# A change to a kernel

A Trainium2 kernel in raw Bass. Each change is traced through the code before it is run; then its result is given, and at the end why.

## The inputs

From the reference program:

~~~python
kernel_name = 'mk_perceiver_d2_seqx_r8_c82c2b'
~~~

The reference program's inputs, by name, type and shape:

~~~text
x: float32 [128, 32, 128]
ctx_768: float32 [128, 257, 96]
L0_xattn_Wq: float32 [128, 1024]
L0_xattn_Wk: float32 [96, 1024]
L0_xattn_Wv: float32 [96, 1024]
L0_xattn_Wo: float32 [1024, 128]
L0_xattn_bo: float32 [128]
L0_attn_Wq: float32 [128, 16, 64]
L0_attn_Wk: float32 [128, 16, 64]
L0_attn_Wv: float32 [128, 16, 64]
L0_attn_Wo: float32 [16, 64, 128]
L0_attn_proj: float32 [64, 64]
L0_attn_W1: float32 [128, 512]
L0_attn_b1: float32 [512]
L0_attn_W2: float32 [512, 128]
L0_attn_b2: float32 [128]
L0_attn_ln1_g: float32 [128]
L0_attn_ln1_b: float32 [128]
L0_attn_ln2_g: float32 [128]
L0_attn_ln2_b: float32 [128]
L0_ffn_gate_w: float32 [8, 128]
L0_ffn_w1: float32 [8, 128, 128]
L0_ffn_b1: float32 [8, 128]
L0_ffn_w2: float32 [8, 128, 128]
L0_ffn_b2: float32 [8, 128]
L0_ffn_w3: float32 [8, 128, 128]
L0_ffn_b3: float32 [8, 128]
L0_ffn_sw1: float32 [256, 128]
L0_ffn_sw2: float32 [256, 128]
L0_ffn_sw3: float32 [128, 256]
L1_xattn_q_w: float32 [128, 128]
L1_xattn_q_b: float32 [128]
L1_xattn_kv_w: float32 [96, 256]
L1_xattn_kv_b: float32 [256]
L1_xattn_proj_w: float32 [128, 128]
L1_xattn_proj_b: float32 [128]
L1_attn_Wq: float32 [128, 128]
L1_attn_Wk: float32 [128, 128]
L1_attn_Wv: float32 [128, 128]
L1_attn_Wo: float32 [128, 128]
L1_attn_bo: float32 [128]
L1_ffn_gate_w: float32 [32, 128]
L1_ffn_expert_gate: float32 [32, 64, 128]
L1_ffn_expert_up: float32 [32, 64, 128]
L1_ffn_expert_down: float32 [32, 128, 64]
L1_ffn_shared_gate_w: float32 [64, 128]
L1_ffn_shared_up_w: float32 [64, 128]
L1_ffn_shared_down_w: float32 [128, 64]
~~~

## The kernel

This version passes the check below. Parts that the changes do not touch are left out, as marked.

~~~python
from contextlib import ExitStack
import numpy as np
import concourse.bass as bass
from concourse import mybir
F32 = mybir.dt.float32
F32R = mybir.dt.float32r
ACT = mybir.ActivationFunctionType
ALU = mybir.AluOpType
AX = mybir.AxisListType
B, N, D = 128, 32, 128
P = 128
T = B * N // P
# ... lines 13 to 17 left out
NQ = 3
# ... lines 19 to 39 left out
class Core:
    def __init__(self, nc, ctx):
# ... lines 42 to 50 left out
        self.ident = sb("ident", [P, P])
        self.sems = []
        self.ps = ctx.enter_context(nc.psum_tensor("ps", [P, 8, 512], F32))
# ... lines 54 to 95 left out
def stage_xattn(nc, k, w, ctx_q, ctx_k, ctx_l, last_mask, scratch, next_loads, x_dram, ident):
    name = "l0"
    with ExitStack() as ctx:
# ... lines 99 to 105 left out
        ps = k.ps
# ... lines 107 to 128 left out
        S_B, T_B, A_B, O_B, X_AT = 0, 4, 6, 7, NQ * P
# ... lines 130 to 133 left out
        out_mm, x_ok, steps, last_ok = sem("out_mm"), sem("x_ok"), sem("steps"), sem("last_ok")
# ... lines 135 to 138 left out
        block = ctx.enter_context(nc.Block())
# ... lines 140 to 148 left out
        def _(sp):
# ... lines 150 to 162 left out
            sp.dma_start(k.ident[:, :], ident).then_inc(w_in, 16)
# ... lines 164 to 191 left out
        def _(pe):
            def turn_x(t):
                pe.wait_ge(xn_ok, t + 1)
                nc.tensor.transpose(ps[:, O_B, X_AT:X_AT + P], xn[:, :], k.ident[:, :]).then_inc(xt_mm, 1)
# ... lines 196 to 219 left out
            def make_chunks():
# ... lines 221 to 223 left out
                for h in range(H):
                    c, q, i, r = h // 2, 64 * (h % 2), h % HG, N * (h // HG)
                    for n in range(NQ):
                        bank = T_B + 2 * (i % 2) + n // 2
                        at_n = (2 * (n % 2) + i // 2) * D
                        last_i = nc.tensor.matmul(ps[r:r + N, bank, at_n:at_n + D], wvT[q:q + 64, c, N * n:N * n + N],
# ... lines 230 to 240 left out
            def sum_heads(n, j, t):
                if n == 0:
                    pe.wait_ge(o_sb, 4 * t + 5)
                    pe.wait_ge(x_ok, t + 1)
# ... lines 245 to 253 left out
            def turn_probs(t, b, has_query):
# ... lines 255 to 258 left out
                for kt in range(2):
                    for hg in range(HG):
                        last_i = nc.tensor.transpose(ps[:, T_B + kt, hg * P:hg * P + P],
                                                     probs[:, b, hg, kt * P:kt * P + P], k.ident[:, :])
                    last_i.then_inc(t_mm, 1)
            def weigh_ctx(v, b, j):
# ... lines 265 to 267 left out
                for c in range(NQ):
                    for kt in range(2):
                        at_k = (b * 2 + kt) * C + N * c
                        for hg in range(HG):
                            last_i = nc.tensor.matmul(ps[N * hg:N * hg + N, O_B, c * P:c * P + P],
# ... lines 273 to 330 left out
        def _(dve):
            def turned(t):
                dve.wait_ge(xt_mm, t + 1)
                nc.vector.tensor_copy(xnT[:, :], ps[:, O_B, X_AT:X_AT + P]).then_inc(xt_sb, 1)
            def moved(v, b, j):
                dve.wait_ge(o_mm, v + 1)
                nc.vector.tensor_copy(oT[:, j, :, b, :], ps[:, O_B, 0:NQ * P].rearrange("c (h n) -> c h n", n=N)
# ... lines 338 to 355 left out
            def residual(t):
                dve.wait_ge(out_mm, t + 1)
                add_to_x_and_count(nc, k, chain, t, ps[:, A_B, 0:D], bo[:, :]).then_inc(x_ok, 1)
# ... lines 359 to 388 left out
            dve.sem_inc(x_ok, 1)
# ... lines 390 to 468 left out
        def _(pool):
            def normal(u, b, j):
                pool.wait_ge(rd_ok, u + 1)
                pr = probs[:, b, :, 0:NK - 1]
                nc.gpsimd.tensor_tensor(pr, pr, rden[:, b, :, None].to_broadcast([P, HG, NK - 1]),
                                        ALU.mult).then_inc(norm_ok, 1)
                nc.gpsimd.tensor_tensor(last_p[:, j, HG * b:HG * b + HG], probs[:, b, :, NK - 1], rden[:, b, :],
                                        ALU.mult).then_inc(lp_ok, 1)
            def spread_last(t, j):
                pool.wait_ge(lt_ok, t + 1)
                nc.gpsimd.tensor_tensor(last_bd[:, j, :, :], last_pT[:, None, :].to_broadcast([P, SEQ, N]),
                                        last_m[:, :, None].to_broadcast([P, SEQ, N]), ALU.mult).then_inc(last_ok, 1)
            def tile(t, j, fills, first=False, x_after=True, last=False):
                for b in range(SEQ):
                    normal(4 * t + b, b, j)
                    if b == 0 and not first:
                        spread_last(t - 1, 1 - j)
            nc.gpsimd.memset(last_w[:, :, :], 0.0).then_inc(cleared, 1)
            pool.wait_ge(m_in, 16)
            pool.wait_ge(lp_set, 1)
            tiles(pool, tile)
            spread_last(T - 1, (T - 1) % 2)
def stage_heads(nc, k, w, ctx_t, ctx_l, last_mask, scratch, next_loads):
    name = "l1"
    with ExitStack() as ctx:
        sb = lambda n, s: ctx.enter_context(nc.sbuf_tensor(f"{name}_{n}", s, F32))
        sem = lambda n: k.sem(f"{name}_{n}")
        ps = k.ps
# ... lines 497 to 514 left out
            def _(sp):
                for dst, src in loads:
                    sp.dma_start(dst[:], src).then_inc(w_in, 16)
                sp.wait_ge(w_in, 16 * len(loads))
            @block.vector
            def _(dve):
                dve.wait_ge(w_in, 16 * len(loads))
                nc.vector.tensor_tensor(wohm[:, :, :], wo[:, None, :].to_broadcast([P, H, D]),
                                        hm[:, :, None].to_broadcast([P, H, D]), ALU.mult).then_inc(masked, 1)
                nc.vector.tensor_tensor(wom[:, :, :], wo[:, None, :].to_broadcast([P, HG, D]),
                                        hm4[:, :, None].to_broadcast([P, HG, D]), ALU.mult)
                nc.vector.tensor_scalar(qbs[:, :], qb[:, :], scale, None, ALU.mult)
            @block.tensor
            def _(pe):
                pe.wait_ge(w_in, 16 * len(loads))
                nc.tensor.matmul(ps[:, 0, 0:B], va[:, :], ctxl[:, :], start=True, stop=True).then_inc(made, 1)
                nc.tensor.matmul(ps[:, 1, 0:B], ka[:, :], ctxl[:, :], start=True, stop=True).then_inc(made, 1)
                pe.wait_ge(masked, 1)
                pe.wait_ge(v_ok, 1)
                for g in range(4):
                    nc.tensor.matmul(ps[:, 4 + g, :], vlast[:, :], wohm[:, HG * g:HG * g + HG, :],
                                     start=True, stop=True).then_inc(made, 1)
            @block.scalar
            def _(act):
                act.wait_ge(made, 1)
                nc.scalar.copy(vlast[:, :], ps[:, 0, 0:B]).then_inc(v_ok, 1)
                act.wait_ge(made, 2)
                nc.scalar.copy(klast[:, :], ps[:, 1, 0:B])
                for g in range(4):
                    act.wait_ge(made, 3 + g)
                    nc.scalar.copy(W[:, HG * g:HG * g + HG, :], ps[:, 4 + g, :].rearrange("p (c n) -> p c n", c=HG))
# ... lines 546 to 560 left out
        S_B, T_B, KV_B, O_B = 0, 4, 6, 7
        X_AT, Q_AT, OUT_AT = 0, P, 2 * P
# ... lines 563 to 567 left out
        lt_ok, last_ok, out_mm, x_ok = sem("lt_ok"), sem("last_ok"), sem("out_mm"), sem("x_ok")
# ... lines 569 to 571 left out
        block = ctx.enter_context(nc.Block())
# ... lines 573 to 581 left out
        def _(sp):
            def load(t, j):
                sp.dma_start(ctxT[0:C, j, :], ctx_t[bass.ds(t, 1), :, :].rearrange(
                    "t c n -> c (t n)")).then_inc(ctx_in[j], 16)
            load(0, 0)
            sp.dma_start(last_m[:, :], last_mask).then_inc(m_in, 16)
            sp.dma_start(scratch, W[:, :, :].rearrange("p h d -> p (h d)")).then_inc(w_out, 16)
            load(1, 1)
            sp.wait_ge(cleared, 1)
            sp.dma_start(last_w[SEQ * HG:SEQ * HG + 1, :, :], w["bo"]).then_inc(lw_in, 16)
            sp.wait_ge(w_out, 16)
            for h4 in range(HG):
                for b in range(SEQ):
                    row = N * h4 + HG * b
                    sp.dma_start(last_w[row:row + HG, :, :],
                                 scratch.rearrange("(t b) (g h d) -> b h g t d", b=SEQ, g=HG, h=HG)[b, h4]
                                 ).then_inc(lw_in, 16)
            for dst, src in next_loads:
                sp.dma_start(dst[:], src).then_inc(next_in, 16)
            with sp.Fori(1, T // 2) as i:
                for j in range(2):
                    sp.wait_ge(kv_mm, 4 * (2 * i + j) - 4)
                    load(2 * i + j, j)
            sp.wait_ge(next_in, 16 * len(next_loads))
        @block.tensor
        def _(pe):
            def turn_x(t):
                pe.wait_ge(xn_ok, t + 1)
                nc.tensor.transpose(ps[:, T_B, X_AT:X_AT + P], xn[:, :], k.ident[:, :]).then_inc(xt_mm, 1)
# ... lines 611 to 628 left out
            def turn_probs(v, b):
                pe.wait_ge(norm_ok, v + 1)
                for kt in range(2):
                    for hg in range(HG):
                        last_i = nc.tensor.transpose(ps[:, T_B + kt, hg * P:hg * P + P],
                                                     probs[:, b, hg, kt * P:kt * P + P], k.ident[:, :])
                    last_i.then_inc(t_mm, 1)
            def values(v, b, j, o_free=True):
                if o_free:
                    pe.wait_ge(o_sb, v)
                for kt in range(2):
                    for hg in range(HG):
                        at_v = V_AT + kt * P + N * hg
                        last_i = nc.tensor.matmul(ps[N * hg:N * hg + N, O_B, 0:P], kv[:, j, b, at_v:at_v + N],
# ... lines 643 to 654 left out
            def tile(t, j, fills, first=False, x_after=True, last=False):
                for b in range(SEQ):
# ... lines 657 to 681 left out
                    if b == 3 and not first:
                        pe.wait_ge(x_ok, t)
# ... lines 684 to 708 left out
        def _(dve):
# ... lines 710 to 724 left out
            def residual(t):
                dve.wait_ge(out_mm, t + 1)
                xt = at(k.x, t)
                nc.vector.tensor_tensor(xt, ps[:, T_B, OUT_AT:OUT_AT + D], xt, ALU.add).then_inc(x_ok, 1)
            def count(t):
                dve.wait_ge(x_ok, t + 1)
# ... lines 731 to 762 left out
        def _(act):
# ... lines 764 to 783 left out
            def store_o(v, b, j):
                act.wait_ge(o_mm, v + 1)
                nc.scalar.copy(oT[:, j, :, b, :], ps[:, O_B, 0:P].rearrange("p (h n) -> p h n", h=HG)).then_inc(o_sb, 1)
# ... lines 787 to 861 left out
def stage_performer(nc, k, bufs):
    dn = float(DH0) ** -0.25
    with ExitStack() as ctx:
        sb = lambda n, s: ctx.enter_context(nc.sbuf_tensor(f"enc_{n}", s, F32))
        ps = k.ps
# ... lines 867 to 870 left out
        with ExitStack() as att:
# ... lines 872 to 904 left out
            X_B, PAIRS = 6, (0, 4, 2)
# ... lines 906 to 925 left out
            def _(pe):
# ... lines 927 to 933 left out
                def turn_in(g):
# ... lines 935 to 937 left out
                    for n in range(4):
                        last = nc.tensor.transpose(ps[:, X_B + g % 2, n * P:n * P + P], xn4[:, g % 2, n, :], k.ident[:, :])
# ... lines 940 to 952 left out
                def largest_row():
                    pe.wait_ge(fin, 1)
                    nc.tensor.transpose(ps[0:1, X_B, 0:P], rowmax[:, :], k.ident[:, :]).then_inc(made, 1)
# ... lines 956 to 964 left out
                def turn(pair, src, sem):
                    for c in range(8):
                        last = nc.tensor.transpose(ps[:, pair + c // 4, (c % 4) * P:(c % 4) * P + P],
                                                   src[:, c * P:c * P + P], k.ident[:, :])
# ... lines 969 to 1188 left out
            def _(pool):
                def step(t, j, has):
                    if has(1):
                        if has(-1):
                            pool.wait_ge(v_mm, t)
                        nc.gpsimd.tensor_copy(xt[:, 1 - j, :, :], xs[:, bass.ds(t + 1, 1), :, :].rearrange(
                            "p t m q -> p (t m) q")).then_inc(xt_ok, 1)
                def halve(g):
                    pool.wait_ge(xf_ok, g + 1)
                    x4 = four(xf[:, g % 2, :])
                    nc.gpsimd.tensor_copy(group_of(0, g), x4).then_inc(xh_ok, 1)
                    pool.wait_ge(xh_ok, g + 1)
                    nc.gpsimd.tensor_tensor(group_of(1, g), x4, group_of(0, g).bitcast(F32), ALU.subtract).then_inc(xl_ok, 1)
                def halve_weights(n, w, src):
                    nc.gpsimd.tensor_copy(wide[:, 2 * w, :], src[:, :]).then_inc(halves, 1)
                    pool.wait_ge(halves, 2 * n + 1)
                    nc.gpsimd.tensor_tensor(wide[:, 2 * w + 1, :], src[:, :], wide[:, 2 * w, :].bitcast(F32),
                                            ALU.subtract).then_inc(halves, 1)
                for g in range(NG):
                    halve(g)
                    if 1 < g < 5:
                        halve_weights(g - 2, *((W_Q, bufs["wq"]), (W_K, bufs["wk"]), (W_V, bufs["wv"]))[g - 2])
                run(pool, step)
        with ExitStack() as net:
# ... lines 1213 to 1225 left out
            T_B, U_B, Y_B = 0, 2, 6
# ... lines 1227 to 1232 left out
            def _(pe):
                def turn(g, j):
                    pe.wait_ge(n_ok, PART * g + PART)
                    for n in range(PART):
                        last = nc.tensor.transpose(ps[:, T_B + j, n * P:n * P + P], n4[:, j, n, :], k.ident[:, :])
# ... lines 1238 to 1335 left out
            def _(act):
                rstd_act(nc, k, act, ln)
                def turned(g, j):
                    act.wait_ge(tr_mm, g + 1)
                    nc.scalar.copy(nT[:, j, :], ps[:, T_B + j, :]).then_inc(tr_ok, 1)
                def below(g, c):
                    if NF * g + c > 1:
                        act.wait_ge(m_ok, NF * g + c - 1)
                    act.wait_ge(up_mm, NF * g + c + 1)
                    nc.scalar.activation(low[:, c % 2, :], ps[:, U_B + c, :], ACT.Relu, bias=down_bias[:, c:c + 1],
                                         scale=-1.0).then_inc(low_ok, 1)
                def expo(g, c, reused):
                    act.wait_ge(low_ok, NF * g + c + 1)
                    if reused:
                        act.wait_ge(h_ok, NF * g + c - 1)
                    nc.scalar.activation(m[:, c % 2, :], low[:, c % 2, :], ACT.Exp, scale=-1.0).then_inc(m_ok, 1)
                def step(g, j, has):
                    if has(0):
                        for c in (0, 1):
                            below(g, c)
                        for c in (0, 1):
                            expo(g, c, has(-1))
                    if has(1):
                        turned(g + 1, 1 - j)
                    if has(0):
                        for c in (2, 3):
                            below(g, c)
                        for c in (2, 3):
                            expo(g, c, True)
                turned(0, 0)
                act.wait_ge(sum_ok, 3)
                groups(step)
            @block.gpsimd
            def _(pool):
                wide = [P, PART, D]
                def step(g, j, has):
                    if has(0):
                        pool.wait_ge(n_ok, PART * g + PART)
                        r, xs = part_of(res, g), part_of(k.x, g)
                        nc.gpsimd.tensor_tensor(r, n4[:, j, :, :], rows[:, 0:1, :].to_broadcast(wide),
                                                ALU.mult).then_inc(base_ok, 1)
                        pool.wait_ge(base_ok, 2 * g + 1)
                        pool.wait_ge(sum_ok, 5)
                        nc.gpsimd.tensor_tensor(r, r, row[:, None, :].to_broadcast(wide), ALU.add).then_inc(base_ok, 1)
                        nc.gpsimd.tensor_tensor(xs, xs, rows[:, 4:5, :].to_broadcast(wide), ALU.add)
                groups(step)
        with ExitStack() as end:
            sem = lambda n: k.sem(f"fin_{n}")
            PART = 4
            NG = T // PART
            n4 = end.enter_context(nc.sbuf_tensor("fin_n4", [P, 2, PART, D], F32))
# ... lines 1387 to 1392 stand in the diff
                act.wait_ge(sh_ok, 1)
                for g in range(NG):
                    if g > 1:
                        act.wait_ge(x_ok, g - 1)
                    for n in range(PART):
                        t = PART * g + n
                        last = nc.scalar.activation(n4[:, g % 2, n, :], res[:, t, :], ACT.Identity, bias=shift[:, t:t + 1],
                                                    scale=k.rstd[:, t:t + 1])
                    last.then_inc(n_ok, 1)
            @block.gpsimd
            def _(pool):
                for g in range(NG):
                    pool.wait_ge(n_ok, g + 1)
                    n = n4[:, g % 2, :, :]
                    nc.gpsimd.tensor_tensor(n, n, rows[:, 3:4, :].to_broadcast([P, PART, D]), ALU.mult).then_inc(g_ok, 1)
            @block.vector
            def _(dve):
                rstd_dve(nc, k, dve, ln, EPS_ENC)
                nc.vector.scalar_tensor_tensor(shift[:, :], k.mean[:, :], -1.0, k.rstd[:, :], ALU.mult,
                                               ALU.mult).then_inc(sh_ok, 1)
                for g in range(NG):
                    dve.wait_ge(g_ok, g + 1)
                    xs = k.x[:, PART * g:PART * g + PART, :]
                    nc.vector.tensor_tensor(xs, n4[:, g % 2, :, :], xs, ALU.add).then_inc(x_ok, 1)
                    dve.wait_ge(x_ok, g + 1)
# ... lines 1418 to 1423 stand in the diff
    nc.vector.tensor_tensor(gt, other, mine, ALU.is_gt)
    nc.vector.tensor_tensor(eq, other, mine, ALU.is_equal).then_inc(count, 1)
    dve.wait_ge(count, base + 1)
    nc.vector.tensor_tensor(eq, eq, lower[:, None, :, :].to_broadcast(shape), ALU.mult).then_inc(count, 1)
    dve.wait_ge(count, base + 2)
    nc.vector.tensor_tensor(gt, gt, eq, ALU.add).then_inc(count, 1)
    dve.wait_ge(count, base + 3)
    nc.vector.tensor_reduce(mask, gt, AX.X, ALU.add).then_inc(count, 1)
    dve.wait_ge(count, base + 4)
    nc.vector.tensor_scalar(mask, mask, float(keep), None, ALU.is_lt).then_inc(count, 1)
    dve.wait_ge(count, base + 5)
def router_logits(nc, k, ctx, name, gate, gate_in, n_experts, logits, sb, sem):
    xn, xnT = sb("xn_r", [P, 2, D]), sb("xnT_r", [P, 2, P])
    xn_ok, xt_mm, xt_sb, lg_mm = sem("xn_ok_r"), sem("xt_mm_r"), sem("xt_sb_r"), sem("lg_mm")
    ps = k.ps
    def tensor(pe):
        pe.sem_inc(xt_mm, 2)
        pe.sem_inc(lg_mm, 2)
        with pe.Fori(0, T // 2) as i:
            for j in range(2):
                pe.wait_ge(xn_ok, 2 * i + j + 1)
                nc.tensor.transpose(ps[:, j, 0:P], xn[:, j, :], k.ident[:, :]).then_inc(xt_mm, 1)
            for j in range(2):
                pe.wait_ge(xt_sb, 2 * i + j + 1)
                nc.tensor.matmul(logits[:, bass.ds((2 * i + j) * n_experts, n_experts)], xnT[:, j, :], gate,
                                 start=True, stop=True).then_inc(lg_mm, 1)
    def vector(dve):
        with dve.Fori(0, T // 2) as i:
            for j in range(2):
                dve.wait_ge(xt_mm, 2 * i + j + 1)
                normalise(nc, k, xn[:, j, :], 2 * i + j).then_inc(xn_ok, 1)
    def scalar(act):
        with act.Fori(0, T // 2) as i:
            for j in range(2):
                act.wait_ge(xt_mm, 2 * i + j + 3)
                act.wait_ge(lg_mm, 2 * i + j + 1)
                nc.scalar.copy(xnT[:, j, :], ps[:, j, 0:P]).then_inc(xt_sb, 1)
    return tensor, vector, scalar, lg_mm
def stage_moe0(nc, k, w):
    ED, NG, G4 = E0 * D, T // 4, 4 * E0
    with ExitStack() as ctx:
        sb = lambda n, s: ctx.enter_context(nc.sbuf_tensor(f"m0_{n}", s, F32))
        sbr = lambda n, s: ctx.enter_context(nc.sbuf_tensor(f"m0_{n}", s, F32R))
        sem = lambda n: k.sem(f"m0_{n}")
        ps = k.ps
# ... lines 1469 to 1491 left out
        (xt_ok, rt_ok, h1_mm, up_mm, x3_mm, h_ok, ht_mm, ht_ok, sa_ok, sh_ok, zo_mm, x_ok, g3_ok, x2_mm, pr_ok, half_ok,
         quarter_ok, y_ok, sum_ok) = [sem(n) for n in (
             "xt_ok rt_ok h1_mm up_mm x3_mm h_ok ht_mm ht_ok sa_ok sh_ok zo_mm x_ok g3_ok x2_mm pr_ok half_ok "
             "quarter_ok y_ok sum_ok").split()]
        H1, X3, HT, UP, ZO = 0, 2, 4, 6, 7
        X_B, L_B, R_B = 0, 2, 4
# ... lines 1498 to 1500 left out
        both = lambda pair: ps[:, pair:pair + 2, :].rearrange("p a b -> p (a b)")
# ... lines 1502 to 1506 left out
        block = ctx.enter_context(nc.Block())
# ... lines 1508 to 1516 left out
        def _(sp):
            sp.dma_start(gate[:, :], w["gate"]).then_inc(g_in, 16)
            sp.dma_start(lower[:, :, :], w["lower"]).then_inc(g_in, 16)
            for dst, src in loads:
                sp.dma_start(dst[:], src).then_inc(w_in, 16)
            sp.wait_ge(g_in, 32)
            sp.wait_ge(w_in, LOADED)
        @block.tensor
        def _(pe):
# ... lines 1526 to 1530 left out
                last.then_inc(lg_mm, 1)
            def wide_up(pair, n, j, s):
                for c in range(2):
                    out = ps[:, pair + c, :]
                    at_c = slice(512 * c, 512 * c + 512)
                    nc.tensor.matmul(out, rt[:, j, :], bias[:, 2 * n, at_c], start=True, stop=False)
                    nc.tensor.matmul(out, xt[:, j, 0, :], wide[:, 2 * n, at_c], start=False, stop=False)
                    nc.tensor.matmul(out, xt[:, j, 0, :], wide[:, 2 * n + 1, at_c], start=False, stop=False)
                    nc.tensor.matmul(out, xt[:, j, 1, :], wide[:, 2 * n, at_c], start=False, stop=True).then_inc(s, 1)
            def shared_up(t):
                for c in range(4):
                    last = nc.tensor.matmul(ps[:, UP, c * P:c * P + P], sw12[:, c * P:c * P + P], at(xf, t),
                                            start=True, stop=True)
                last.then_inc(up_mm, 1)
            def step(t, i, g, first=False, left=None):
                j, nxt = i % 2, left != 0
                if not first:
                    pe.wait_ge(pr_ok, t)
                pe.wait_ge(h_ok, t + 1)
                for e in range(E0):
                    last = nc.tensor.transpose(ps[:, HT + e // 4, (e % 4) * P:(e % 4) * P + P],
                                               z[:, e * P:e * P + P], k.ident[:, :])
                last.then_inc(ht_mm, 1)
                pe.wait_ge(sh_ok, t + 1)
                if not first:
                    pe.wait_ge(x_ok, t)
                for c in range(2):
                    last = nc.tensor.matmul(ps[:, ZO, 0:D], sh[:, c * P:c * P + P], sw3[:, c, :],
                                            start=c == 0, stop=c == 1)
                last.then_inc(zo_mm, 1)
                if nxt:
                    pe.wait_ge(xt_ok, t + 2)
                    pe.wait_ge(rt_ok, t + 2)
                    wide_up(H1, 0, 1 - j, h1_mm)
                    shared_up(t + 1)
                pe.wait_ge(ht_ok, t + 1)
                for c in range(2):
                    nc.tensor.matmul(ps[:, HT + c, :], ones[:, :], bias[:, 1, 512 * c:512 * c + 512], start=True, stop=False)
                    for e in range(4 * c, 4 * c + 4):
                        last = nc.tensor.matmul(ps[:, HT + c, (e % 4) * P:(e % 4) * P + P], hT[:, e * P:e * P + P],
                                                w2[:, e * D:e * D + D], start=False, stop=e % 4 == 3)
                last.then_inc(x2_mm, 1)
# ... lines 1573 to 1580 stand in the diff
                pe.wait_ge(xa_ok, g + 1)
                for n in range(4):
                    last = nc.tensor.transpose(ps[:, X_B + g % 2, n * P:n * P + P], xn4[:, g % 2, n, :], k.ident[:, :])
                last.then_inc(xt_mm, 1)
# ... lines 1585 to 1590 stand in the diff
                last = nc.tensor.transpose(ps[:, R_B + g // 4, (g % 4) * P:(g % 4) * P + P],
                                           rp[:, g, :, :].rearrange("p a b -> p (a b)"), k.ident[:, :])
                if g % 4 == 3:
                    last.then_inc(rp_mm, 1)
            pe.wait_ge(w_in, LOADED)
            pe.wait_ge(xf_ok, NG)
            pe.wait_ge(rp_ok, 2)
            shared_up(0)
            pe.wait_ge(wl_ok, 2)
            pe.wait_ge(bl_ok, 3)
            pe.wait_ge(ones_ok, 1)
            pe.wait_ge(xt_ok, 1)
            pe.wait_ge(rt_ok, 1)
            wide_up(H1, 0, 0, h1_mm)
            pe.wait_ge(gain_ok, 1)
            wide_up(X3, 1, 0, x3_mm)
            groups(pe, step)
        @block.scalar
        def _(act):
            def normal(g):
                if g > 1:
                    act.wait_ge(xt_mm, g - 1)
                for n in (2, 3):
                    t = 4 * g + n
                    last = nc.scalar.activation(xn4[:, g % 2, n, :], k.x[:, t, :], ACT.Identity, bias=shift[:, t:t + 1],
                                                scale=k.rstd[:, t:t + 1])
                last.then_inc(xa_ok, 1)
            def turned(g):
                act.wait_ge(xt_mm, g + 1)
                nc.scalar.copy(xf[:, 4 * g:4 * g + 4, :], four(X_B + g % 2)).then_inc(xf_ok, 1)
            def silus(t):
                act.wait_ge(up_mm, t + 1)
                nc.scalar.activation(sa[:, :], ps[:, UP, 0:2 * P], ACT.Silu).then_inc(sa_ok, 1)
                for e in range(E0):
                    if e % 4 == 0:
                        act.wait_ge(h1_mm, 2 * t + e // 4 + 1)
                    last = nc.scalar.activation(z[:, e * P:e * P + P], ps[:, H1 + e // 4, (e % 4) * P:(e % 4) * P + P],
                                                ACT.Silu, scale=at(score, t)[:, e:e + 1])
                last.then_inc(h_ok, 1)
            def step(t, i, g, first=False, left=None):
                act.wait_ge(ht_mm, t + 1)
                nc.scalar.copy(hT[:, :], both(HT)).then_inc(ht_ok, 1)
# ... lines 1633 to 1655 left out
        def _(dve):
# ... lines 1657 to 1698 left out
            def step(t, i, g, first=False, left=None):
# ... lines 1700 to 1703 left out
                nc.vector.tensor_tensor(at(k.x, t), ps[:, ZO, 0:D], at(k.x, t), ALU.add).then_inc(x_ok, 1)
# ... lines 1705 to 1775 left out
        def _(pool):
# ... lines 1777 to 1785 left out
            def summed(t):
# ... lines 1787 to 1793 left out
                pool.wait_ge(x_ok, t + 1)
# ... lines 1795 to 1833 left out
def stage_alibi(nc, k, bufs, moe, next_loads):
    with ExitStack() as ctx:
        sb = lambda n, s: ctx.enter_context(nc.sbuf_tensor(f"al_{n}", s, F32))
        sem = lambda n: k.sem(f"al_{n}")
        ps = k.ps
# ... lines 1839 to 1853 left out
        (ln, set_ok, xn_ok, xt_mm, xt_sb, kq_mm, kq_ok, v_mm, v_ok, kbd_ok, bo_ok, s_mm, mx_ok, sub_ok, exp_ok, pt_ok,
         o_mm, rec_ok, o_ok, at_mm, at_ok, wo_mm, x_ok) = [sem(n) for n in (
             "ln set_ok xn_ok xt_mm xt_sb kq_mm kq_ok v_mm v_ok kbd_ok bo_ok s_mm mx_ok sub_ok exp_ok pt_ok "
             "o_mm rec_ok o_ok at_mm at_ok wo_mm x_ok").split()]
        S_B, KQ_B, V_B, O_B, X_B = 0, 4, 5, 6, 7
# ... lines 1859 to 1861 left out
        block = ctx.enter_context(nc.Block())
# ... lines 1863 to 1874 left out
            for t in range(T - 4, T + 1):
                step(t, t % 2, within(t))
        def part(n):
            return n // 2, slice(HALF * (n % 2), HALF * (n % 2) + HALF)
        @block.sync
        def _(sp):
            for dst, src in next_loads:
                sp.dma_start(dst[:], src).then_inc(next_in, 16)
            sp.wait_ge(next_in, 16 * len(next_loads))
        @block.tensor
        def _(pe):
            def scores(t):
                pe.wait_ge(sub_ok, t + 1)
                pe.nop(nofuse=True)
                for hg in range(HG):
                    r = N * hg
                    for b in range(SEQ):
                        nc.tensor.matmul(ps[N * b:N * b + N, S_B + hg, 0:HG * N], k.ident[r:r + N, r:r + N],
                                         alibi[r:r + N, HG * hg:HG * hg + HG, :], start=True, stop=False)
                pe.wait_ge(kbd_ok, t + 1)
                pe.nop(nofuse=True)
                for hg in range(HG):
                    r = N * hg
                    for b in range(SEQ):
                        last = nc.tensor.matmul(ps[N * b:N * b + N, S_B + hg, 0:HG * N], kq[r:r + N, 1, N * b:N * b + N],
                                                kbd[r:r + N, b, :, :], start=False, stop=True)
                last.then_inc(s_mm, 1)
            def keys_queries(t, j):
                pe.wait_ge(xt_sb, t + 1)
                nc.tensor.matmul(ps[:, KQ_B, 0:P], wk[:, :], xnT[:, j, :], start=True, stop=True)
                nc.tensor.matmul(ps[:, KQ_B, P:2 * P], wqs[:, :], xnT[:, j, :], start=True, stop=True).then_inc(kq_mm, 1)
            def value(t, j):
                pe.wait_ge(v_ok, t + 1)
                nc.tensor.matmul(ps[:, V_B, 0:P], xnT[:, j, :], wv[:, :], start=True, stop=True).then_inc(v_mm, 1)
            def values(t, j):
                pe.wait_ge(pt_ok, t + 1)
                pe.wait_ge(v_ok, t + 2)
                pe.nop(nofuse=True)
                for h in range(H):
                    for b in range(SEQ):
                        r = N * b
                        last = nc.tensor.matmul(ps[r:r + N, O_B, DA * h:DA * h + DA], pT[r:r + N, j, h, :],
                                                va[r:r + N, j, h, :], start=True, stop=True)
                last.then_inc(o_mm, 1)
            def step(t, j, has):
                if has(1):
                    scores(t + 1)
                if has(-1):
                    pe.wait_ge(o_ok, t)
                    pe.wait_ge(x_ok, t)
                    nc.tensor.transpose(ps[:, X_B, A_AT:A_AT + P], o[:, :, :].rearrange("p h d -> p (h d)"),
                                        k.ident[:, :]).then_inc(at_mm, 1)
                if has(3):
                    pe.wait_ge(xn_ok, t + 4)
# ... lines 1929 to 1934 stand in the diff
                    if has(3):
                        pe.wait_ge(xt_sb, t + 4)
                    nc.tensor.matmul(ps[:, X_B, W_AT:W_AT + D], aT[:, :], wo[:, :], start=True, stop=True).then_inc(wo_mm, 1)
                if has(0):
                    values(t, j)
            pe.wait_ge(set_ok, 3)
            run(pe, step)
        @block.scalar
        def _(act):
            def normal(t):
                nc.scalar.activation(xn[:, :], at(k.x, t), ACT.Identity, bias=shift[:, bass.ds(t, 1)],
                                     scale=k.rstd[:, bass.ds(t, 1)]).then_inc(xn_ok, 1)
            def step(t, j, has):
                if has(3):
                    act.wait_ge(xt_mm, t + 4)
                if has(-1):
                    act.wait_ge(at_mm, t)
                    nc.scalar.copy(aT[:, :], ps[:, X_B, A_AT:A_AT + P]).then_inc(at_ok, 1)
                if has(3):
                    nc.scalar.copy(xnT[:, 1 - j, :], ps[:, X_B, 0:P]).then_inc(xt_sb, 1)
                if has(1):
                    act.wait_ge(v_mm, t + 2)
                    nc.scalar.copy(va[:, 1 - j, :, 0:DH1],
                                   ps[:, V_B, 0:P].rearrange("p (h d) -> p h d", h=H)).then_inc(v_ok, 1)
                if has(2):
                    act.wait_ge(kq_mm, t + 3)
                    nc.scalar.copy(kq[:, :, :], ps[:, KQ_B, 0:2 * P].rearrange("p (a q) -> p a q", a=2)).then_inc(kq_ok, 1)
                if has(1):
                    act.wait_ge(sub_ok, t + 3)
                    nc.scalar.activation(e[:, :, :], e[:, :, :], ACT.Exp).then_inc(exp_ok, 1)
                if has(4):
                    normal(t + 4)
                if not has(4) and has(0):
                    m, cols = part(t + 4 - T)
                    if t == T - 4:
                        act.wait_ge(next_in, 16 * len(next_loads))
                    nc.scalar.copy(wide[:, 2 * m, cols], raw[m][:, cols]).then_inc(wh_ok, 1)
            act.sem_inc(v_ok, 1)
            rstd_act(nc, k, act, ln)
            act.wait_ge(set_ok, 3)
            normal(0)
            run(act, step)
        @block.vector
        def _(dve):
# ... lines 1979 to 1991 left out
            def residual(t):
# ... lines 1993 to 1995 left out
                nc.vector.tensor_tensor(xt, ps[:, X_B, W_AT:W_AT + D], xt, ALU.add).then_inc(x_ok, 1)
# ... lines 1997 to 2000 left out
            def count(t):
                dve.wait_ge(x_ok, t + 2)
                nc.vector.nop(nofuse=True)
                nc.vector.bn_stats(at(k.stats, t), at(k.x, t))
            def divide(t):
                dve.wait_ge(o_mm, t + 1)
                src = ps[:, O_B, 0:H * DA].rearrange("p (h d) -> p h d", h=H)
# ... lines 2008 to 2023 left out
            dve.sem_inc(x_ok, 1)
            run(dve, step)
        @block.gpsimd
        def _(pool):
            def step(t, j, has):
                if has(2):
                    pool.wait_ge(kq_ok, t + 3)
                    shape = [P, SEQ, HG, N]
                    nc.gpsimd.tensor_tensor(kbd[:, :, :, :], kq[:, 0, :].rearrange("p (b n) -> p b n", b=SEQ)[
                        :, :, None, :].to_broadcast(shape), hm4[:, None, :, None].to_broadcast(shape),
                        ALU.mult).then_inc(kbd_ok, 1)
                    xt = at(k.x, t + 2)
                    nc.gpsimd.tensor_tensor(xt, xt, bo[:, :], ALU.add).then_inc(bo_ok, 1)
                if not has(4) and has(0):
                    m, cols = part(t + 4 - T)
                    pool.wait_ge(wh_ok, t + 5 - T)
                    nc.gpsimd.tensor_tensor(wide[:, 2 * m + 1, cols], raw[m][:, cols], wide[:, 2 * m, cols].bitcast(F32),
                                            ALU.subtract)
            run(pool, step)
def stage_moe1(nc, k, bufs):
    UNITS, START = [8, 8, 6, 6, 5], [0, 8, 16, 22, 28]
    NU, NX, NG = len(UNITS), E1 + 1, 8
# ... lines 2046 to 2048 left out
    with ExitStack() as ctx:
# ... lines 2050 to 2052 left out
        ps = k.ps
# ... lines 2054 to 2067 left out
        (xt_ok, gu_mm, sg_ok, hh_raw, hh_ok, tr_mm, tr_ok, dn_mm, cb_ok, x_ok) = [sem(n) for n in (
            "xt_ok gu_mm sg_ok hh_raw hh_ok tr_mm tr_ok dn_mm cb_ok x_ok").split()]
        G_B, T_B, ACC = 0, 4, 6
        X_B, L_B = 0, 2
# ... lines 2072 to 2074 left out
        block = ctx.enter_context(nc.Block())
        @block.tensor
        def _(pe):
# ... lines 2078 to 2080 left out
                    t = 4 * g + n
                    at_t = (t % 16) * E1
                    last = nc.tensor.matmul(ps[:, L_B + t // 16, at_t:at_t + E1], xf4[:, g % 2, n, :], gate[:, :],
                                            start=True, stop=True)
                last.then_inc(lg_mm, 1)
            def gates(g, j):
                n, c = UNITS[g] * I1, START[g] * I1
                b = G_B + 2 * ((NU * j + g) % 2)
                for half in range(2):
                    last = product(nc, ps[:, b + half, 0:n], [xt[:, j, m, :] for m in range(2)],
                                   [wide[:, 2 * half + m, c:c + n] for m in range(2)])
                last.then_inc(gu_mm, 1)
            def chunks(g):
                return [(c, min(P, (UNITS[g] - 2 * c) * I1)) for c in range((UNITS[g] + 1) // 2)]
            def turn_h(g, j, v):
                par = (NU * j + g) % 2
                pe.wait_ge(hh_ok, v + 1)
                for c, n in chunks(g):
                    if n < P:
                        nc.tensor.nop(nofuse=True)
                    last = nc.tensor.transpose(ps[0:n, T_B + par, c * P:c * P + P], hh[:, par, c * P:c * P + n],
                                               k.ident[:, :])
                last.then_inc(tr_mm, 1)
            def down(g, j, v):
                par = (NU * j + g) % 2
                pe.wait_ge(tr_ok, v + 1)
                for c, n in chunks(g):
                    last = nc.tensor.matmul(ps[:, ACC, 0:D], hT[0:n, par, c * P:c * P + P], wd[0:n, START[g] // 2 + c, :],
                                            start=g == 0 and c == 0, stop=n < P)
                last.then_inc(dn_mm, 1)
            def tile(t, j, first=False, last=False):
                for g in range(NU):
                    v = NU * t + g
                    if g < NU - 1:
                        gates(g + 1, j)
                    elif not last:
                        pe.wait_ge(xt_ok, t + 2)
                        gates(0, 1 - j)
                    if g > 0:
                        if g == 1 and not first:
                            pe.wait_ge(x_ok, t)
                        down(g - 1, j, v - 1)
# ... lines 2123 to 2129 stand in the diff
                pe.wait_ge(xa_ok, g + 1)
                for n in range(4):
                    last = nc.tensor.transpose(ps[:, X_B + g % 2, n * P:n * P + P], xn4[:, g % 2, n, :], k.ident[:, :])
                last.then_inc(xt_mm, 1)
                if g:
                    route(g - 1)
            route(NG - 1)
            pe.wait_ge(xt_ok, 1)
            pe.wait_ge(xf_ok, NG)
            gates(0, 0)
            pe.wait_ge(sg_sc, 2)
            tile(0, 0, first=True)
            with pe.Fori(0, T // 2 - 1) as i:
                tile(2 * i + 1, 1)
                tile(2 * i + 2, 0)
            tile(T - 1, 1, last=True)
            down(NU - 1, 1, NU * T - 1)
        @block.scalar
        def _(act):
            def normal(g):
                if g > 1:
                    act.wait_ge(xt_mm, g - 1)
                for n in (2, 3):
                    t = 4 * g + n
                    last = nc.scalar.activation(xn4[:, g % 2, n, :], k.x[:, t, :], ACT.Identity, bias=shift[:, t:t + 1],
                                                scale=k.rstd[:, t:t + 1])
                last.then_inc(xa_ok, 1)
            def turned(g):
                act.wait_ge(xt_mm, g + 1)
                if g > 1:
                    act.wait_ge(xl_ok, g - 1)
                    act.wait_ge(lg_mm, g - 1)
                nc.scalar.copy(xf4[:, g % 2, :, :], four(X_B + g % 2)).then_inc(xf_ok, 1)
            def sigmoids(half):
                act.wait_ge(lg_mm, 4 * half + 4)
                nc.scalar.activation(sc[:, 16 * half:16 * half + 16, :].rearrange("p t e -> p (t e)"), logits[:, half, :],
                                     ACT.Sigmoid).then_inc(sg_sc, 1)
            def silu(g, j, v):
                par, n = (NU * j + g) % 2, UNITS[g] * I1
                act.wait_ge(gu_mm, v + 1)
                nc.scalar.activation(sg[:, par, 0:n], ps[:, G_B + 2 * par, 0:n], ACT.Silu).then_inc(sg_ok, 1)
            def moved(g, j, v):
# ... lines 2172 to 2201 left out
        def _(dve):
# ... lines 2203 to 2305 left out
            def out(t):
                dve.wait_ge(dn_mm, NU * t + NU)
                nc.vector.tensor_tensor(at(k.x, t), ps[:, ACC, 0:D], at(k.x, t), ALU.add).then_inc(x_ok, 1)
# ... lines 2309 to 2360 left out
        def _(pool):
            def high(g):
                pool.wait_ge(xf_ok, g + 1)
                nc.gpsimd.tensor_copy(group(0, g), xf4[:, g % 2, :, :]).then_inc(xh_ok, 1)
            def tile_in(t, j):
                nc.gpsimd.tensor_copy(xt[:, j, :, :], xs[:, bass.ds(t, 1), :, :].rearrange(
                    "p t m q -> p (t m) q")).then_inc(xt_ok, 1)
            def weigh(g, j, v):
                par, n = (NU * j + g) % 2, UNITS[g]
                pool.wait_ge(hh_raw, v + 1)
                h = hh[:, par, 0:n * I1].rearrange("p (e i) -> p e i", e=n)
                nc.gpsimd.tensor_tensor(h, h, comb_t[:, j, START[g]:START[g] + n, None].to_broadcast([P, n, I1]),
                                        ALU.mult).then_inc(hh_ok, 1)
            def tile(t, j, first=False, last=False):
                for g in range(NU):
                    weigh(g, j, NU * t + g)
                    if g == 1 and not last:
                        if not first:
                            pool.wait_ge(gu_mm, NU * t)
                        tile_in(t + 1, 1 - j)
            for g in range(NG):
                high(g)
            pool.wait_ge(xl_ok, NG)
            tile_in(0, 0)
            tile(0, 0, first=True)
            with pool.Fori(0, T // 2 - 1) as i:
                tile(2 * i + 1, 1)
                tile(2 * i + 2, 0)
            tile(T - 1, 1, last=True)
# ... lines 2390 to 2392 left out
        block = ctx.enter_context(nc.Block())
        @block.sync
        def _(sp):
            sp.dma_start(out_dram.rearrange("(t p) d -> p t d", p=P), k.x[:, :, :]).then_inc(stored, 16)
            sp.wait_ge(stored, 16)
def program(nc, d, out, scratch):
    with ExitStack() as ctx:
        k = Core(nc, ctx)
        with ExitStack() as layer0:
            enc, enc_loads = performer_weights(nc, layer0, {n[2:]: a for n, a in d.items() if n.startswith("e_")})
            stage_xattn(nc, k, {n[3:]: a for n, a in d.items() if n.startswith("a0_")},
                        d["ctx_q"], d["ctx_k"], d["ctx_l"], d["last_mask"], scratch, enc_loads, d["x"], d["ident"])
# ... lines 2405 to 2415 left out
def layout(v):
# ... lines 2417 to 2428 left out
    d = {"x": x, "ident": np.eye(P, dtype=f), "ctx_t": ctx_t, "ctx_q": ctx_q, "ctx_k": ctx_k, "ctx_l": ctx_l,
# ... lines 2430 to 2478 left out
    both = lambda e, sh: np.concatenate([np.asarray(v[e]).reshape(E1 * I1, D), np.asarray(v[sh])]).T
# ... lines 2480 to 2499 left out
~~~

## The check

Each version is built for the chip and then run in the instruction-level simulator with its race detector on. The run must end, and the outputs must be finite and agree with the reference within bounds. A version can fail by a data race, a semaphore race, a deadlock, NaN or inf, wrong values, a read of memory that it has not written, or a refusal by the build. The simulator fills memory that was never written with NaN and refuses most reads of bytes that still belong to an earlier tile. The race detector takes semaphore waits and drains, with what follows from them, as order. Queue order serves between TensorE's matmuls and transposes, except in the row-tile case below; on another engine it does not order a compute instruction's write after an earlier compute instruction's read, whatever the distance. It also counts as data races, when nothing orders them, two engines on one PSUM bank and 32-partition quadrant, reads included; two matmuls from different row tiles of one tiling mode into one bank and quadrant; and two Pool instructions in which different Q7 cores both read or both write the same 16 partitions, the cores being counted from each operand's start partition. A wait on an engine's compute instruction covers its earlier compute instructions. Most reads of SBUF or PSUM bytes last written under another tensor's name are refused, padding included.

## Change 1, to the kernel above

~~~diff
--- before.py
+++ after.py
@@ -1387,6 +1387,10 @@
             shift = end.enter_context(nc.sbuf_tensor("fin_shift", [P, T], F32))
             ln, sh_ok, n_ok, g_ok, x_ok = sem("ln"), sem("sh_ok"), sem("n_ok"), sem("g_ok"), sem("x_ok")
             block = end.enter_context(nc.Block())
+            @block.tensor
+            def _(pe):
+                pe.wait_ge(x_ok, NG - 1)
+                keep_clock(nc, k, 7, 8)
             @block.scalar
             def _(act):
                 rstd_act(nc, k, act, ln)
@@ -1418,6 +1422,9 @@
                     for n in range(PART):
                         t = PART * g + n
                         nc.vector.bn_stats(k.stats[:, t, :], k.x[:, t, :])
+def keep_clock(nc, k, bank, n):
+    for _ in range(n):
+        nc.tensor.matmul(k.ps[:, bank, 0:P], k.ident[:, :], k.ident[:, :], start=True, stop=True)
 def ranked_mask(nc, dve, count, s, gt, eq, lower, mask, n, keep, base):
     shape = [P, T, n, n]
     mine, other = s[:, :, :, None].to_broadcast(shape), s[:, :, None, :].to_broadcast(shape)
@@ -1573,8 +1580,10 @@
                 if nxt:
                     pe.wait_ge(g3_ok, t + 1)
                     wide_up(X3, 1, 1 - j, x3_mm)
+            keep_clock(nc, k, 7, 8)
             pe.wait_ge(g_in, 32)
             for g in range(NG):
+                keep_clock(nc, k, 7, 1)
                 if g > 1:
                     pe.wait_ge(xf_ok, g - 1)
                 pe.wait_ge(xv_ok, g + 1)
@@ -1585,6 +1594,7 @@
                 if g:
                     route(g - 1)
             route(NG - 1)
+            keep_clock(nc, k, 7, 40)
             pe.wait_ge(st, 10)
             pe.wait_ge(zero_ok, 1)
             for g in range(NG):
@@ -1929,6 +1939,9 @@
                     nc.tensor.transpose(ps[:, X_B, 0:P], xn[:, :], k.ident[:, :]).then_inc(xt_mm, 1)
                 if has(2):
                     keys_queries(t + 2, j)
+                if has(-1):
+                    keep_clock(nc, k, O_B, 2)
+                if has(2):
                     value(t + 2, j)
                 if has(-1):
                     pe.wait_ge(at_ok, t)
@@ -2123,7 +2136,9 @@
                     elif not first:
                         down(NU - 1, 1 - j, v - 1)
                     turn_h(g, j, v)
+            keep_clock(nc, k, 7, 8)
             for g in range(NG):
+                keep_clock(nc, k, 7, 1)
                 if g > 1:
                     pe.wait_ge(xf_ok, g - 1)
                 pe.wait_ge(xv_ok, g + 1)
~~~

### Trace

1. The hunks, in order.
 - Hunk 1 (final part of `stage_performer`): a new PE body waits `x_ok >= NG - 1`, then calls `keep_clock(nc, k, 7, 8)`.
 - Hunk 2: defines `keep_clock`: n matmuls of `k.ident` by `k.ident` into `k.ps[:, bank, 0:P]`, start and stop both True, no semaphore.
 - Hunk 3 (`stage_moe0`): 8 such matmuls into bank 7 before `pe.wait_ge(g_in, 32)`, and one per trip of the router loop.
 - Hunk 4: 40 more into bank 7 after `route(NG - 1)`.
 - Hunk 5 (`stage_alibi`): two into bank `O_B` = 6 between `keys_queries` and `value`, under `has(-1)`; `value` keeps its `has(2)` guard.
 - Hunk 6 (`stage_moe1`): 8 into bank 7 at the start, and one per trip.

2. Legality of the operation. The output is [128, 128] fp32, 512 bytes of a 2 KiB bank. Both operands are SBUF fp32 [128, 128], with K = M = N = 128. TensorE writing PSUM is its only output path, and `ps` is an F32 tensor of 8 banks, so indices 6 and 7 exist. `k.ident` is filled by `sp.dma_start(k.ident[:, :], ident).then_inc(w_in, 16)` in the first stage and is already read by transposes in every later one that uses TensorE. It belongs to `Core`, so its name and bytes stay. No printed line rewrites it. The result is the identity, hence finite.

3. Are new stage-opening matmuls ordered after the previous stage? In moe1, PE formerly met `xv_ok` and `xa_ok` waits before its first write; now 9 writes to bank 7 come first. The last alibi step ends with DVE reading bank 7 (`ps[:, X_B, W_AT:W_AT + D]`, X_B = 7) after `wo_mm`. PE itself has nothing left in that step that waits for this residual. The order therefore rests wholly on the block boundary.
 Printed code settles what the boundary gives. In `stage_heads`, ACT fills `W` in one block, and the next block starts with `load(0, 0)`, the mask load and `sp.dma_start(scratch, W...)`, with no wait on ACT. In the last block, `sp.dma_start(out_dram..., k.x[:, :, :])` has no wait before it, although DVE writes `k.x` in moe1. Those accesses are race-free in the passing version only because a block boundary orders all engines. The same boundary orders DVE's bank 7 read before moe1's first new matmul.

4. Hunk 1 semaphore. T = 128·32/128 = 32, PART = 4, NG = 8, so PE waits for 7. DVE increments `x_ok` once per g by `nc.vector.tensor_tensor(xs, ...).then_inc(x_ok, 1)`: 1 at g = 0, 4 at g = 3, 8 at g = 7. Only DVE increments it, so no different increment can meet the wait. DVE waits on Pool, Pool on ACT, ACT on DVE's `x_ok` of two groups back; none waits on PE. The value 7 is reached, so the wait ends.

5. Hunk 1 PSUM. Printed accesses of this part are to `n4`, `res`, `shift`, `rows`, `k.x` and `k.stats`, all SBUF. The bodies of `rstd_act` and `rstd_dve` are left out, but they finish before the first group that `x_ok` counts: DVE's by program order ahead of its increment, ACT's ahead of its `n_ok`, which reaches DVE through Pool. Bank 7 has no visible rival after `x_ok` reaches 7.

6. moe0, hunks 3 and 4. The router uses X_B + g % 2 = banks 0 and 1, L_B from 2, and R_B + g // 4 = 4 and 5. Bank 7 is ZO, written only in `step` by `nc.tensor.matmul(ps[:, ZO, 0:D], ...)` and read by DVE for the residual after `zo_mm`. All 8 + 8 + 40 matmuls precede `groups(pe, step)` on PE. The first ZO matmul has `start=c == 0`, so it overwrites the identity left there. Both are full 128-row matmuls, where TensorE order serves: the Trainium skill's PSUM page states that matmuls start and complete in program order. DVE then waits on a later PE instruction, which covers the earlier ones. Some DVE lines of moe0 are left out; no printed one reads bank 7 during routing.

7. Does a keep-clock matmul break an open accumulation? `start=True` clears bits over its bank × quadrants. In moe0 and moe1's router, bank 7 holds no group. In moe1, ACC is bank 6, G_B covers 0 to 3, T_B 4 and 5, so bank 7 is otherwise idle for the whole stage. Nothing reads it there.

8. alibi, the shared bank. O_B = 6 is written by `values(t)` and read by DVE's `divide(t)`. Could the new write hit `divide(t-1)`, or lose `values` data? In step t PE first does `if has(-1): pe.wait_ge(o_ok, t)` and transposes `o`, the quotient of tile t-1. Trips: t = 0 has no `-1`, so no new matmul. At t = 1 the wait is `o_ok >= 1`, divide(0) done; then two matmuls into bank 6; then `values(1, ...)`. At t = 16 the wait is 16, divide(15). At t = T = 32 the wait is 32, divide(31), after which no `values` follows. Part of `divide` is left out, but that same wait already guarded `values(t)` overwriting this bank, so every DVE read of tile t-1 is behind it. The next read, `dve.wait_ge(o_mm, t + 1)`, follows the last matmul of `values(t)`.

9. Row tiles in bank 6. `values` uses K = 32 slices `pT[r:r + N, ...]`, row tile b into quadrant b; the new matmul spans all 128 rows. From values(t-1) to the new write, the chain `o_mm` → DVE → `o_ok` → PE is a semaphore path. From the new write to values(t), no semaphore is evident: `v_ok >= t + 2` counts the initial increment plus copies of tiles 0 to t, earlier work, and the producer of `pt_ok` is left out. Is queue order enough there? The stated conflict is between different row tiles of one tiling mode; a full-array matmul and 32-row tiles are different modes. moe1 `down` also puts `hT[0:n]` with n < P behind full-K matmuls in one ACC group, with only queue order between. So full array followed by a smaller row tile in one bank is ordered.

10. Data in bank 6. Each `values` matmul has `start=True, stop=True` and covers its DA columns for every h and b, so all H·DA columns read by `divide` are rewritten after the identity. No stale column reaches DVE.

11. alibi neighbours. `value(t + 2, j)` is still behind its own `v_ok` wait and still under `has(2)`. Next come `at_ok`, `xt_sb` and the `wo` matmul, unchanged. The new matmuls wait on nothing and signal nothing, so no cycle can form.

12. Weighing. The riskiest access is the write into alibi's bank 6, closed by `pe.wait_ge(o_ok, t)` before it and by `o_mm` on the later `values`. Second is moe1's unguarded opening write to bank 7, closed by the block boundary that the final store of `k.x` also needs. Residual doubt lies in left-out lines and in the mode change in step 9. The forecast is a pass.

Verdict before the run: it passes the check (chance of passing: 88 in 100).

### Result

The version passed the check. It also gave the right result on a Trainium2 chip.

## Why change 1 passed

A near version failed with a data race:

~~~text
PsumBankConflict: PSUM bank conflict (core 0): PE WRITE(ps) and the earlier Activation READ(ps) both use PSUM bank 5, partitions 0-31, and nothing orders them: the earlier instruction is Activation instruction #2610 and engine PE is only synchronized with Activation instructions through #2609.
Prior Instruction I-10507 : ACT TensorCopy wait:S[al_v_mm]>=32 out=[dt.float32@al_va_set+144:[[288, 128], [9, 16], [1, 8]]] in=[dt.float32@ps_set+2560:[[4096, 128], [1, 128]]]  update:S[al_v_ok]++1
[cut]
~~~

From that version to this one:

~~~diff
--- before.py
+++ after.py
@@ -1928,6 +1928,4 @@
                 last.then_inc(o_mm, 1)
             def step(t, j, has):
-                if has(-1):
-                    keep_clock(nc, k, V_B, 1)
                 if has(1):
                     scores(t + 1)
@@ -1943,5 +1941,5 @@
                     keys_queries(t + 2, j)
                 if has(-1):
-                    keep_clock(nc, k, O_B, 1)
+                    keep_clock(nc, k, O_B, 2)
                 if has(2):
                     value(t + 2, j)
~~~

The riskiest new access is alibi's `keep_clock(nc, k, O_B, 2)`, which writes bank 6, the bank out of which DVE divides tile t-1. Earlier in the same step, under the same `has(-1)`, PE runs `pe.wait_ge(o_ok, t)`. That wait already let `values(t)` overwrite the bank. It holds on every trip, t = 32 included, and on each trip up to t = 31 `values` then rewrites all 16·9 = 144 columns; at t = 32 no `values` and no read follows.

The near version had `keep_clock(nc, k, V_B, 1)` at the head of `step`. The message names PE's write and an ACT read of bank 5 (2560/512), with the copy waiting `al_v_mm` >= 32, so t + 2 = 32: the copy of tile 31, in step 30. In step t, `value(t + 2)` waits `v_ok >= t + 3`, covering that step's copy, but only under `has(2)`, so up to t = 29. In step 30 the last `v_ok` wait is `values(30)`'s, for 32; the copy raises it to 33. The wait for 33 stands in `values(31)`, after the new write, so likely step 31 raced.

The rule, from the check and the Trainium skill's PSUM page: two engines on one bank and quadrant need an order, reads included.

The trace in hindsight. Step 8 decided it: `pe.wait_ge(o_ok, t)` stands ahead of the bank 6 matmuls on every trip that has them. No step that the forecast rests on is false; step 5's list leaves out the printed `k.mean` and `k.rstd`, and in step 8 `scores(t + 1)` stands before the wait that it puts first. Recounted: `x_ok` reaches 8 against a wait for 7, and `v_ok >= t + 2` is the initial 1 plus t + 1 copies. Step 8 leaned on the left-out part of `divide`, step 5 on the bodies of `rstd_act` and `rstd_dve`, step 6 on left-out DVE lines, and step 3 inferred the block boundary's order from printed code. The pass settles these doubts for the checker, and step 9's change from full array to 32-row tiles as well; the right result on the chip is a separate observation.

To carry over. When filler matmuls are added to a software-pipelined step, find for the chosen PSUM bank the wait that covers its last reader, and check that this wait comes before the filler on the final trips too, where guards such as `has(2)` drop it.
